# A change to a kernel

A Trainium2 kernel in raw Bass. Each change is traced through the code before it is run; then its result is given, and at the end why.

## The inputs

From the reference program:

~~~python
kernel_name = 'mk_flamingo_gated_d1_seqx_r4_d4fdd2'
~~~

The reference program's inputs, by name, type and shape:

~~~text
x: float32 [1, 2048, 256]
ctx_1024: float32 [1, 1601, 256]
g_xattn: float32 [1]
g_ffn: float32 [1]
L0_ffn_gate_w: float32 [256, 8]
L0_ffn_gate_b: float32 [8]
L0_ffn_expert_w: float32 [8, 256, 512]
L0_ffn_expert_b: float32 [8, 512]
L0_ffn_out_w: float32 [512, 256]
L0_ffn_out_b: float32 [256]
~~~

## The kernel

This version passes the check below. Parts that the changes do not touch are left out, as marked.

~~~python
from contextlib import ExitStack
import concourse.bass as bass
from concourse import mybir
ALU = mybir.AluOpType
ACT = mybir.ActivationFunctionType
F32 = mybir.dt.float32
F16 = mybir.dt.float16
I32 = mybir.dt.int32
AX_X = mybir.AxisListType.X
P = 128
BANK = 512
LN2 = 0.6931471805599453
PROB_SHIFT = 10 * LN2
CTX_SCALE = 2.0 ** 16
C_UNSCALE = 2.0 ** -16
W_SCALE = 2.0 ** 8
# ... lines 17 to 33 left out
):
    _, T, D = x.shape
    S = ctx_rows.shape[1]
    NE, H, _ = expert_wt.shape
    O = out_w.shape[1]
    NT = T // P
    NS = -(-S // P)
    NF = S // P
    REST = S - NF * P
    KD = D // P
# ... lines 44 to 51 stand in the diff
    NSL = NT + NE - 1
    ROW = D + 3
    R_RS, R_NMR, R_ID = D, D + 1, D + 2
    NOBODY = 1 << 20
    REGION = T + P
    EMPTY0 = NE * REGION
# ... lines 58 to 60 left out
    with ExitStack() as stack:
        def sb(name, shape, dt):
            return stack.enter_context(nc.sbuf_tensor(name, shape, dt))
# ... lines 64 to 67 left out
        xr_id = xr[:, :, :].bitcast(I32)[:, :, R_ID]
# ... lines 69 to 71 left out
        wT = prob[:, :, :].rearrange("p b t -> p (b t)").bitcast(F16).rearrange(
            "p (u s c d) -> p u s c d", u=WU, s=2, c=KH)
        yT_hi = sb("yT_hi", [P, KD, T], F16)
        yT_lo = sb("yT_lo", [P, KD, T], F16)
        fold_hi, fold_lo = yT_hi, yT_lo
        cT_hi = sb("cT_hi", [P, NS, D], F16)
        cT_lo = sb("cT_lo", [P, NS, D], F16)
        ctxn_hi, ctxn_lo = cT_hi, cT_lo
# ... lines 80 to 88 stand in the diff
        late = ctx[:, :, :].rearrange("p j d -> p (j d)")
        y2 = late[:, 0:4 * D].rearrange("p (b d) -> p b d", b=4)
        y2T = late[:, 4 * D:8 * D].bitcast(F16).rearrange("p (b s k t) -> p b s k t", b=4, s=2, k=KD)
        bias_f = late[0:NE, 8 * D:9 * D]
# ... lines 93 to 95 left out
        before = late[:, rest + NE * NT:rest + NE * (NT + NE)].rearrange("p (e f) -> p e f", e=NE)
# ... lines 97 to 99 left out
        empty = sb("empty", [P, ROW], F32)
        empty_id = empty[:, :].bitcast(I32)[:, R_ID:R_ID + 1]
        ow_hi = sb("ow_hi", [P, KH, O], F16)
        ow_lo = sb("ow_lo", [P, KH, O], F16)
        eb = sb("eb", [P, KH, NE], F32)
        eb_hi = sb("eb_hi", [P, KH, NE], F16)
        eb_lo = sb("eb_lo", [P, KH, NE], F16)
        ob = sb("ob", [NE, O], F32)
        gw = sb("gw", [P, KD, NE], F32)
        gw_hi = sb("gw_hi", [P, KD, NE], F16)
        gw_lo = sb("gw_lo", [P, KD, NE], F16)
        gb = sb("gb", [P, NE], F32)
        gates = sb("gates", [P, 2], F32)
        tgates = sb("tgates", [P, 2], F32)
        gscale = sb("gscale", [P, 3], F32)
        ctxn = sb("ctxn", [P, D], F32)
        ident = sb("ident", [P, P], F32)
        ones16 = sb("ones16", [P, P], F16)
        lower16 = sb("lower16", [P, P], F16)
        desc = sb("desc", [P, NE], F32)
        count_i = sb("count_i", [P, NSL], I32)
        first_i = sb("first_i", [P, NE], I32)
        where_i = sb("where_i", [P, NSL, NE], I32)
        first = sb("first", [P, NE], F32)
        where0 = sb("where0", [P, NSL, NE], F32)
        slots = sb("slots", [P, NSL], F32)
# ... lines 126 to 131 stand in the diff
        sd = sb("sd", [P, NT], F32)
        rs = sb("rs", [P, NT], F32)
        newt = sb("newt", [P, NT], F32)
        nmr = sb("nmr", [P, NT], F32)
        smax = sb("smax", [P, NS], F32)
        nbias = sb("nbias", [P, NS], F32)
# ... lines 138 to 141 left out
        bsd = sb("bsd", [P, 2], F32)
# ... lines 143 to 147 left out
        seen = sb("seen", [P, NT + 1, NE], F16)
# ... lines 149 to 153 left out
        slot_f = sb("slot_f", [P, NSL], F32)
        slot_off = sb("slot_off", [P, NSL], I32)
# ... lines 156 to 162 stand in the diff
        sorted_rows = nc.dram_tensor("sorted_rows", [NE * REGION + P, ROW], F32, kind="Internal").ap()
        def sems(text):
            return [sem(name) for name in text.split()]
        x_loaded = [sem(f"x_loaded{g}") for g in range(NX)]
        ctxT_loaded = [sem(f"ctxT_loaded{g}") for g in range(3)]
        ew_loaded = [sem(f"ew_loaded{w}") for w in range(WS)]
        slot_loaded = [sem(f"slot_loaded{s}") for s in range(NSL)]
        ctx_loaded, small_loaded, ow_loaded, bias_loaded, bias_spread = sems(
            "ctx_loaded small_loaded ow_loaded bias_loaded bias_spread")
        emptied, sorted_out, padded, out_stored = sems("emptied sorted_out padded out_stored")
        ident_zeroed, eps_ready, ident_ready, consts_ready, empty_ready, iota_done = sems(
            "ident_zeroed eps_ready ident_ready consts_ready empty_ready iota_done")
        stat6_done, stat2_done, sd_ready, rs_done, nmr_done, y_act, y_dve, y_pool = sems(
# ... lines 176 to 188 stand in the diff
        logits_ready, lg_done, lmax_done, wsel_done, wmax_done, onehot_ready, seen_ready = sems(
            "logits_ready lg_done lmax_done wsel_done wmax_done onehot_ready seen_ready")
        rank_ready, place_added, place_masked, place_ready = sems("rank_ready place_added place_masked place_ready")
        counts_ready, route_step, pad_row_ready, slot_off_ready, slot_row_ready = sems(
            "counts_ready route_step pad_row_ready slot_off_ready slot_row_ready")
        z_act, z_dve, zT_ready, zT_hi_done, zT_lo_done, o_ready, o_done = sems(
# ... lines 195 to 197 left out
        ctx_full = ctx_rows[:, 0:NF * P, :].rearrange("a (j p) d -> p (a j) d", p=P)
        ctx_rest = ctx_rows[0, NF * P:S, :]
        ctxT_view = ctx_cols.rearrange("(k p) s -> p k s", p=P)
        CT_CUTS = (0, 2 * P, 8 * P, S)
        def group_io(n):
# ... lines 203 to 208 stand in the diff
            sp.dma_start(xt[:, 0:XG, :], x_view[:, 0:XG, :]).then_inc(x_loaded[0], 16)
            for g in range(1, NX):
                sp.dma_start(xt[:, XG * g:XG * (g + 1), :], x_view[:, XG * g:XG * (g + 1), :]).then_inc(x_loaded[g], 16)
            for g in range(1, 3):
                a, b = CT_CUTS[g:g + 2]
                sp.dma_start(ctxT[:, :, a:b], ctxT_view[:, :, a:b]).then_inc(ctxT_loaded[g], 16)
            sp.dma_start(ow, out_w.rearrange("(c p) o -> p c o", p=P)).then_inc(ow_loaded, 16)
# ... lines 216 to 221 left out
            for e in range(NE):
                if e >= WS:
                    sp.wait_ge(wT_lo_done, KD * (e - WS + 1))
                sp.dma_start(ew[:, e % WS, :, :], expert_wt[e].rearrange("(c p) d -> p c d", p=P)).then_inc(ew_loaded[e % WS], 16)
            sp.wait_ge(bias_step, 4)
            sp.wait_ge(c_ready, NT)
            for h in range(2):
# ... lines 229 to 239 stand in the diff
                row = nc.sync.value_load(slot_row[0:1, s:s + 1], min_val=0, max_val=EMPTY0)
                sp.dma_start(srt[:, s, :], sorted_rows[bass.ds(row, P), :]).then_inc(slot_loaded[s], 16)
            sp.wait_ge(out_stored, 16 * NSL)
        @block.gpsimd
        def _(pool):
            nc.gpsimd.memset(eps[:, :], EPS).then_inc(eps_ready, 1)
            nc.gpsimd.memset(ident[:, :], 0.0).then_inc(ident_zeroed, 1)
            pool.wait_ge(ident_zeroed, 1)
            nc.gpsimd.affine_select(out=ident[:, :], in_=ident[:, :], compare_op=ALU.not_equal, fill=1.0,
                                    base=0, pattern=[[-1, P]], channel_multiplier=1).then_inc(ident_ready, 1)
            def split_columns(j, r):
                hi, lo = [t[:, j, :].rearrange("p (k c) -> p k c", k=KD)[:, :, 0:r] for t in (cT_hi, cT_lo)]
                src = ctxT[:, :, j * P:j * P + r]
                nc.gpsimd.tensor_copy(hi, src).then_inc(cT_hi_done, 1)
                pool.wait_ge(cT_hi_done, j + 1)
                nc.gpsimd.tensor_tensor(lo, src, hi, ALU.subtract).then_inc(cT_ready, 1)
# ... lines 256 to 263 left out
            split_columns(1, P)
            pool.wait_ge(ctxT_loaded[1], 16)
            for g in range(1, NX):
                norm_tile(g)
                split_columns(g + 1, P)
# ... lines 269 to 298 stand in the diff
                pool.wait_ge(ctxn_done, j + 1)
                nc.gpsimd.tensor_copy(hi, ctxn[0:r, :]).then_inc(ctxn_hi_done, 1)
                pool.wait_ge(ctxn_hi_done, j + 1)
                nc.gpsimd.tensor_tensor(lo, ctxn[0:r, :], hi, ALU.subtract).then_inc(ctxn_ready, 1)
                pool.wait_ge(p_hi_ready, j + 1)
# ... lines 304 to 314 stand in the diff
                                             xr[:, i, :], None).then_inc(sorted_out, 16)
            for s in range(NSL):
                pool.wait_ge(o_done, s + 1)
                nc.gpsimd.indirect_dma_start(out_rows, bass.IndirectOffsetOnAxis(ap=srt_id[:, s, R_ID:R_ID + 1], axis=0),
                                             srt[:, s, 0:D], None, bounds_check=T - 1, oob_is_err=False).then_inc(out_stored, 16)
        @block.scalar
        def _(act):
            act.dma_start(ctxT[:, :, 0:CT_CUTS[1]], ctxT_view[:, :, 0:CT_CUTS[1]]).then_inc(ctxT_loaded[0], 16)
            act.dma_start(gates[:, 0:1], g_xattn.rearrange("(a b) -> a b", a=1).broadcast_to([P, 1])).then_inc(small_loaded, 16)
            act.dma_start(gates[:, 1:2], g_ffn.rearrange("(a b) -> a b", a=1).broadcast_to([P, 1])).then_inc(small_loaded, 16)
            act.dma_start(gw[:, :, :], gate_w.rearrange("(k p) e -> p k e", p=P)).then_inc(small_loaded, 16)
# ... lines 326 to 332 stand in the diff
                                     bias=eps[:, 0:1]).then_inc(sd_ready, 1)
            def norm_tiles(g):
                act.wait_ge(nmr_done, g + 1)
                for i in range(XG * g, XG * g + 2):
                    nc.scalar.activation(ynorm[:, i, :], xt[:, i, :], ACT.Identity, bias=nmr[:, i:i + 1],
                                         scale=rs[:, i:i + 1]).then_inc(y_act, 1)
            def group_high(n):
                src, (hi, _) = group_io(n)
# ... lines 341 to 355 stand in the diff
                act.wait_ge(nbias_ready, j + 1)
                if not below(j, 2):
                    act.wait_ge(p_lo_ready, j - 1)
                    act.wait_ge(p_lo_pool_ready, j - 1)
                nc.scalar.activation(prob[0:r, b, :], ps[0:r, 4 * b:4 * b + 4, :].rearrange("p a c -> p (a c)"), ACT.Exp,
                                     bias=nbias[0:r, bass.ds(j, 1)], accum_out=zsum[0:r, bass.ds(j, 1)]).then_inc(exp_done, 1)
                act.wait_ge(exp_done, j + 1)
                nc.scalar.activation(p_hi[0:r, bass.ds(j, 1), :].rearrange("p a t -> p (a t)"), prob[0:r, b, :],
# ... lines 364 to 389 stand in the diff
                if not below(i, 2):
                    act.wait_ge(logits_ready, i - 1)
                nc.scalar.activation(y2T[:, b, 0, :, :], ps[:, T_BANKS[0], 0:D].rearrange("p (k t) -> p k t", k=KD),
                                     ACT.Copy).then_inc(y2T_hi_done, 1)
# ... lines 394 to 405 left out
            def step(s, u):
                y2T_out(s - 1, 1 - u)
                norm2(s, u)
            norm2(0, 0)
            for s in (1, 2, 3):
                for n in range((s - 1) * 3, min(s * 3, WU)):
                    weight_hi(n)
                step(s, s % 2)
# ... lines 414 to 424 stand in the diff
                if s >= 4:
                    act.wait_ge(zT_ready, s - 3)
                nc.scalar.activation(y2[:, s % 4, :], srt[:, s, 0:D], ACT.Identity, bias=srt[:, s, R_NMR:R_NMR + 1],
                                     scale=srt[:, s, R_RS:R_RS + 1]).then_inc(z_act, 1)
            def slot_hi(s):
                act.wait_ge(zT_ready, s + 1)
                if s >= 4:
                    act.wait_ge(o_ready, s - 3)
# ... lines 433 to 441 stand in the diff
        def _(dve):
# ... lines 443 to 446 left out
            def scale(g):
# ... lines 448 to 506 left out
            def split_prob(j, b, r):
# ... lines 508 to 513 left out
                nc.vector.tensor_scalar(ctxn[0:r, :], ctx[0:r, c, :].rearrange("p a d -> p (a d)"), rz[0:r, c],
                                        gscale[0:r, 0:1], ALU.mult, ALU.mult).then_inc(ctxn_done, 1)
                dve.wait_ge(p_hi_ready, j + 1)
                nc.vector.tensor_tensor(p_lo[0:r, c, 0:POOL_T].rearrange("p a t -> p (a t)"), prob[0:r, b, 0:POOL_T],
                                        p_hi[0:r, c, 0:POOL_T].rearrange("p a t -> p (a t)"), ALU.subtract).then_inc(p_lo_ready, 1)
            row_max(0, 0, P)
# ... lines 520 to 531 stand in the diff
                split_prob(j - 1, 1, P)
                row_max(j + 1, 1, P)
                split_prob(j, 0, P)
# ... lines 535 to 556 stand in the diff
                dve.wait_ge(bias_step, 2)
                nc.vector.tensor_copy(bias_hl[:, 0, :], bias_f).then_inc(bias_step, 1)
                dve.wait_ge(bias_step, 3)
                nc.vector.tensor_tensor(bias_hl[:, 1, :], bias_f, bias_hl[:, 0, :], ALU.subtract).then_inc(bias_step, 1)
            def choose(i):
# ... lines 562 to 583 left out
            def place_add(i):
                dve.wait_ge(rank_ready, i + 1)
                nc.vector.tensor_tensor(placing[:, :], rank_ps, first[:, :], ALU.add).then_inc(place_added, 1)
            def place_mask(i):
                dve.wait_ge(place_added, i + 1)
                nc.vector.tensor_tensor(placing[:, :], placing[:, :], onehot[:, bass.ds(i, 1), :].rearrange("p a e -> p (a e)"),
                                        ALU.mult).then_inc(place_masked, 1)
            def place_sum(i):
                dve.wait_ge(place_masked, i + 1)
                with nc.allow_low_precision(reason="small whole numbers"):
                    nc.vector.tensor_reduce(place[:, bass.ds(i, 1)], placing[:, :], AX_X, ALU.add).then_inc(place_ready, 1)
# ... lines 595 to 616 left out
            def route():
                step = [0]
                def done(ins):
                    step[0] += 1
                    ins.then_inc(route_step, 1)
                    dve.wait_ge(route_step, step[0])
                dve.wait_ge(counts_ready, 1)
                nc.vector.tensor_tensor(pad_row[:, :], count_ps, first[:, :], ALU.add).then_inc(pad_row_ready, 1)
                done(nc.vector.tensor_tensor(full, count_ps.unsqueeze(2).broadcast_to([P, NE, NT]),
                                             thr[:, :].unsqueeze(1).broadcast_to([P, NE, NT]), ALU.is_gt))
                done(nc.vector.tensor_reduce(tiles[:, :], full, AX_X, ALU.add))
# ... lines 628 to 633 stand in the diff
                                        ALU.is_le).then_inc(route_step, 1)
                done(nc.vector.scalar_tensor_tensor(out=where, in0=start[:, :].unsqueeze(1).broadcast_to([P, NSL, NE]),
# ... lines 636 to 649 stand in the diff
                if not below(s, 2):
                    choose(s - 2)
                if not below(s, 1):
                    y2T_low(s - 1, 1 - u)
# ... lines 654 to 682 stand in the diff
                    dve.wait_ge(zT_ready, s - 3)
                nc.vector.tensor_scalar(y2[:, s % 4, :], srt[:, s, 0:D], srt[:, s, R_RS:R_RS + 1], srt[:, s, R_NMR:R_NMR + 1],
                                        ALU.mult, ALU.add).then_inc(z_dve, 1)
            def slot_lo(s):
                dve.wait_ge(zT_hi_done, s + 1)
                nc.vector.tensor_tensor(y2T[:, s % 4, 1, :, :], ps[:, T_BANKS[s % 2], 0:D].rearrange("p (k t) -> p k t", k=KD),
                                        y2T[:, s % 4, 0, :, :], ALU.subtract).then_inc(zT_lo_done, 1)
            def slot_sum(s):
                dve.wait_ge(o_ready, s + 1)
                if s % 2 == 0:
                    dve.wait_ge(z_act, s // 2 + 1)
# ... lines 694 to 701 stand in the diff
                    slot_sum(s - 1)
            slot_sum(NSL - 1)
        @block.tensor
        def _(pe):
            def transposes(n):
                bank = ps[:, 6 + n % 2, :]
                if n >= 2:
                    pe.wait_ge(tr_hi_done, n - 1)
                    pe.wait_ge(tr_lo_done, n - 1)
                g = n // 2
                if n % 2 == 0:
                    pe.wait_ge(y_act, 2 * g + 2)
                else:
                    pe.wait_ge(y_dve, g + 1)
                    pe.wait_ge(y_pool, g + 1)
                for k in range(KD):
                    for h in range(2):
                        ins = nc.tensor.transpose(bank[:, (2 * k + h) * P:(2 * k + h + 1) * P],
                                                  ynorm[:, 2 * n + h, k * P:(k + 1) * P], ident[:, :])
                ins.then_inc(tr_ready, 1)
# ... lines 722 to 737 left out
            def first_scores(j, c):
                pe.wait_ge(tr_hi_done, NG if j == 1 and c >= 2 else 2 * c + 2)
                pe.wait_ge(tr_lo_done, NG if j == 1 and c >= 2 else 2 * c + 2)
                pe.wait_ge(cT_ready, j + 1)
                ins = score_products(j, j, P, [c])
                if c == NC - 1:
                    ins.then_inc(scores_ready, 1)
# ... lines 745 to 757 stand in the diff
            first_scores(1, 3)
            with pe.Fori(1, NF // 2) as h:
                scores(2 * h, 0, P)
                scores(2 * h + 1, 1, P)
# ... lines 762 to 773 stand in the diff
            def bias_products():
# ... lines 775 to 781 stand in the diff
            def attend(i, b, tiles):
                if 0 in tiles and not below(i, 2):
                    pe.wait_ge(x1_done, i - 1)
                for j in tiles:
                    r = P if j < NF else REST
                    for m, (left, right) in enumerate(((p_hi, ctxn_hi), (p_hi, ctxn_lo), (p_lo, ctxn_hi))):
                        ins = nc.tensor.matmul(ps[:, C_BANKS[b], 0:D], left[0:r, j, bass.ds(i * P, P)], right[0:r, j, :],
                                               start=j == 0 and m == 0, stop=j == NS - 1 and m == 2)
                if NS - 1 in tiles:
                    ins.then_inc(c_ready, 1)
            def y2_transposes(i, b):
                pe.wait_ge(y2_ready, i + 1)
                if not below(i, 1):
                    pe.wait_ge(y2T_lo_done, i)
                for k in range(KD):
                    ins = nc.tensor.transpose(ps[:, T_BANKS[0], k * P:(k + 1) * P], y2[:, b, k * P:(k + 1) * P], ident[:, :])
                ins.then_inc(y2T_ready, 1)
            def logits(i, b):
                pe.wait_ge(y2T_lo_done, i + 1)
                if not below(i, 1):
                    pe.wait_ge(lg_done, i)
                m = 0
                for k in range(KD):
                    for part, other in ((0, gw_hi), (0, gw_lo), (1, gw_hi)):
                        ins = nc.tensor.matmul(logits_ps, y2T[:, b, part, k, :], other[:, k, :], start=m == 0, stop=m == 3 * KD - 1)
                        m += 1
                ins.then_inc(logits_ready, 1)
            def ranks(i):
# ... lines 810 to 823 stand in the diff
            pe.wait_ge(w_ready, 4)
# ... lines 825 to 834 left out
            attend(1, 1, range(EARLY, NS))
            def step(s, u):
                attend(s, u, range(4))
                logits(s - 2, u)
                attend(s, u, range(4, 10))
# ... lines 840 to 847 stand in the diff
                step(2 * h + 1, 1)
# ... lines 849 to 868 stand in the diff
                    pe.wait_ge(zT_lo_done, s - 1)
                for k in range(KD):
# ... lines 871 to 877 stand in the diff
                nc.tensor.matmul(dst, ones16[0:2, :], bias2[:, bass.ds(off, O)], start=True, stop=False)
                pe.wait_ge(zT_lo_done, s + 1)
                m = 0
                for k in range(KD):
                    for part, other in ((0, fold_hi), (0, fold_lo), (1, fold_hi)):
                        ins = nc.tensor.matmul(dst, y2T[:, s % 4, part, k, :], other[:, k, bass.ds(off, O)],
# ... lines 884 to 891 stand in the diff
_INS = [('x', None), ('ctx_1024', None), ('ctx_1024', (2, 1, 0)), ('g_xattn', None), ('g_ffn', None), ('L0_ffn_gate_w', None),
# ... lines 893 to 919 left out
~~~

## The check

Each version is built for the chip and then run in the instruction-level simulator with its race detector on. The run must end, and the outputs must be finite and agree with the reference within bounds. A version can fail by a data race, a semaphore race, a deadlock, NaN or inf, wrong values, a read of memory that it has not written, or a refusal by the build. The simulator fills memory that was never written with NaN and refuses most reads of bytes that still belong to an earlier tile. The race detector takes semaphore waits and drains, with what follows from them, as order. Queue order serves between TensorE's matmuls and transposes, except in the row-tile case below; on another engine it does not order a compute instruction's write after an earlier compute instruction's read, whatever the distance. It also counts as data races, when nothing orders them, two engines on one PSUM bank and 32-partition quadrant, reads included; two matmuls from different row tiles of one tiling mode into one bank and quadrant; and two Pool instructions in which different Q7 cores both read or both write the same 16 partitions, the cores being counted from each operand's start partition. A wait on an engine's compute instruction covers its earlier compute instructions. Most reads of SBUF or PSUM bytes last written under another tensor's name are refused, padding included.

## Change 1, to the kernel above

~~~diff
--- before.py
+++ after.py
@@ -44,8 +44,8 @@
     KH = H // P
     NC = T // BANK
     WS = 3
-    WU = 8
     NU = NE * KD
+    WU = NU // 2
     XG = 4
     NX = NT // XG
     POOL_T = T - BANK
@@ -80,9 +80,11 @@
         p_hi = sb("p_hi", [P, NS, T], F16)
         p_lo = sb("p_lo", [P, NS, T], F16)
         ow = p_lo[:, NF, :].bitcast(F32).rearrange("p (c o) -> p c o", c=KH)
+        wT_late = [p[:, NF - KH:NF, :] for p in (p_hi, p_lo)]
         srt = p_lo[:, :, :].rearrange("p j t -> p (j t)")[:, 0:NSL * ROW * 2].bitcast(F32).rearrange("p (s w) -> p s w", w=ROW)
         srt_id = p_lo[:, :, :].rearrange("p j t -> p (j t)")[:, 0:NSL * ROW * 2].bitcast(I32).rearrange("p (s w) -> p s w", w=ROW)
         bias2 = p_hi[0:2, 0, 0:NE * O]
+        assert NSL * ROW * 2 <= (NF - KH) * T and WU <= NT
         stage = sb("stage", [P, KD * S], F32)
         ctxT = stage[:, :].rearrange("p (k s) -> p k s", k=KD)
         ew = stage[:, 0:WS * KH * D].rearrange("p (w c d) -> p w c d", w=WS, c=KH)
@@ -126,6 +128,7 @@
         thr = sb("thr", [P, NT], F32)
         earlier = sb("earlier", [P, NE, NE], F32)
         eps = sb("eps", [P, 1], F32)
+        spare = sb("spare", [P, 2], F32)
         held = sb("held", [P, 1], F32)
         stat6 = sb("stat6", [P, NT, 6], F32)
         stat2 = sb("stat2", [P, NT, 2], F32)
@@ -156,7 +159,7 @@
         slot_row = sb("slot_row", [P, NSL], I32)
         pad_row = sb("pad_row", [P, NE], I32)
         ps = stack.enter_context(nc.psum_tensor("ps", [P, 8, BANK], F32))
-        C_BANKS, FOLD_BANKS, T_BANKS, G_BANK, R_BANK = (7, 5), (2, 3), (6, 0), 1, 4
+        C_BANKS, FOLD_BANKS, T_BANKS, G_BANK, R_BANK, BIAS_BANK = (7, 5), (2, 3, 4), (6, 0), 1, 0, 4
         logits_ps = ps[:, G_BANK, 0:NE]
         rank_ps = ps[:, R_BANK, 0:NE]
         count_ps = ps[:, R_BANK, NE:2 * NE]
@@ -176,13 +179,13 @@
             "stat6_done stat2_done sd_ready rs_done nmr_done y_act y_dve y_pool")
         tr_ready, tr_hi_done, tr_lo_done, cT_hi_done, cT_ready = sems(
             "tr_ready tr_hi_done tr_lo_done cT_hi_done cT_ready")
-        tanh_done, gscale_ready, w_hi_done, w_ready = sems("tanh_done gscale_ready w_hi_done w_ready")
+        tanh_done, gscale_ready, w_scaled, w_hi_done, w_ready = sems("tanh_done gscale_ready w_scaled w_hi_done w_ready")
         scores_ready, smax_done, nbias_ready, exp_done, p_hi_ready, p_lo_ready, p_lo_pool_ready = sems(
             "scores_ready smax_done nbias_ready exp_done p_hi_ready p_lo_ready p_lo_pool_ready")
         rz_ready, ctxn_done, ctxn_hi_done, ctxn_ready = sems("rz_ready ctxn_done ctxn_hi_done ctxn_ready")
         bias_acc, bias_step = sems("bias_acc bias_step")
-        wT_hi_done, wT_lo_done, fold_ready, fold_hi_done, fold_lo_done = sems(
-            "wT_hi_done wT_lo_done fold_ready fold_hi_done fold_lo_done")
+        wT_scaled, wT_hi_done, wT_lo_done, fold_ready, fold_hi_done, fold_lo_done = sems(
+            "wT_scaled wT_hi_done wT_lo_done fold_ready fold_hi_done fold_lo_done")
         c_ready, x1_done, b6_done, b2_done, bsd_ready, brs_done, bnmr_ready = sems(
             "c_ready x1_done b6_done b2_done bsd_ready brs_done bnmr_ready")
         y2_ready, y2T_ready, y2T_hi_done, y2T_lo_done = sems("y2_ready y2T_ready y2T_hi_done y2T_lo_done")
@@ -203,6 +206,8 @@
             src = ps[:, 6 + n % 2, :].rearrange("p (k c) -> p k c", k=KD)
             return src, [t[:, :, 2 * n * P:2 * (n + 1) * P] for t in (yT_hi, yT_lo)]
         NG = NT // 2
+        def weights(n, part):
+            return wT[:, n, part, :, :] if n < WU else wT_late[part][:, :, (n - WU) * P:(n - WU + 1) * P]
         block = stack.enter_context(nc.Block())
         @block.sync
         def _(sp):
@@ -229,11 +234,11 @@
                 sp.dma_start(bias2[h:h + 1, :].rearrange("a (e o) -> a e o", e=NE),
                              bias_hl[:, h, :]).then_inc(bias_spread, 16)
             sp.wait_ge(pad_row_ready, 1)
-            sp.wait_ge(sorted_out, 16 * NT)
             for e in range(NE):
                 row = nc.sync.value_load(pad_row[0:1, e:e + 1], min_val=e * REGION, max_val=e * REGION + T)
                 sp.dma_start(sorted_rows[bass.ds(row, P), :], empty[:, :]).then_inc(padded, 16)
             sp.wait_ge(slot_row_ready, 1)
+            sp.wait_ge(sorted_out, 16 * NT)
             sp.wait_ge(padded, 16 * NE)
             sp.wait_ge(emptied, 16)
             for s in range(NSL):
@@ -269,30 +274,8 @@
             for j in range(NX + 1, 8):
                 split_columns(j, P)
             pool.wait_ge(ctxT_loaded[2], 16)
-            for j in range(8, NS):
-                split_columns(j, P if j < NF else REST)
-            nc.gpsimd.memset(empty[:, :], 0.0).then_inc(empty_ready, 1)
-            pool.wait_ge(empty_ready, 1)
-            nc.gpsimd.memset(empty_id, NOBODY).then_inc(empty_ready, 1)
-            nc.gpsimd.memset(ones16[:, :], 1.0).then_inc(iota_done, 1)
-            nc.gpsimd.memset(lower16[:, :], 1.0).then_inc(iota_done, 1)
-            nc.gpsimd.memset(earlier[:, :, :], 1.0).then_inc(iota_done, 1)
-            nc.gpsimd.iota(count_i[:, :], pattern=[[1, NSL]], base=0, channel_multiplier=0).then_inc(iota_done, 1)
-            nc.gpsimd.iota(first_i[:, :], pattern=[[REGION, NE]], base=0, channel_multiplier=0).then_inc(iota_done, 1)
-            nc.gpsimd.iota(where_i[:, :, :], pattern=[[P, NSL], [REGION, NE]], base=-EMPTY0, channel_multiplier=0).then_inc(iota_done, 1)
-            pool.wait_ge(iota_done, 6)
-            nc.gpsimd.affine_select(out=lower16[:, :], in_=lower16[:, :], compare_op=ALU.is_gt, fill=0.0,
-                                    base=0, pattern=[[1, P]], channel_multiplier=-1).then_inc(consts_ready, 1)
-            nc.gpsimd.affine_select(out=earlier[:, :, :], in_=earlier[:, :, :], compare_op=ALU.is_gt, fill=0.0,
-                                    base=0, pattern=[[1, NE], [-1, NE]], channel_multiplier=0).then_inc(consts_ready, 1)
-            nc.gpsimd.tensor_copy(slots[:, :], count_i[:, :]).then_inc(consts_ready, 1)
-            nc.gpsimd.tensor_scalar(thr[:, :], count_i[:, 0:NT], float(P), None, ALU.mult).then_inc(consts_ready, 1)
-            nc.gpsimd.tensor_copy(first[:, :], first_i[:, :]).then_inc(consts_ready, 1)
-            nc.gpsimd.tensor_copy(where0[:, :, :], where_i[:, :, :]).then_inc(consts_ready, 1)
-            nc.gpsimd.memset(seen[:, 0, :], 0.0).then_inc(consts_ready, 1)
-            for e in range(NE):
-                nc.gpsimd.memset(desc[:, e:e + 1], float(NE - e)).then_inc(consts_ready, 1)
-            nc.gpsimd.iota(xr_id, pattern=[[1, NT]], base=0, channel_multiplier=NT).then_inc(consts_ready, 1)
+            split_columns(8, P)
+            split_columns(9, P)
             def normalise_context(j, b, r):
                 hi = ctxn_hi[0:r, bass.ds(j, 1), :].rearrange("p a d -> p (a d)")
                 lo = ctxn_lo[0:r, bass.ds(j, 1), :].rearrange("p a d -> p (a d)")
@@ -304,11 +287,72 @@
                 nc.gpsimd.tensor_tensor(p_lo[0:r, bass.ds(j, 1), POOL_T:T].rearrange("p a t -> p (a t)"), prob[0:r, b, POOL_T:T],
                                         p_hi[0:r, bass.ds(j, 1), POOL_T:T].rearrange("p a t -> p (a t)"),
                                         ALU.subtract).then_inc(p_lo_pool_ready, 1)
-            with pool.Fori(0, NF // 2) as h:
+            def constants():
+                nc.gpsimd.memset(empty[:, :], 0.0).then_inc(empty_ready, 1)
+                pool.wait_ge(empty_ready, 1)
+                nc.gpsimd.memset(empty_id, NOBODY).then_inc(empty_ready, 1)
+                nc.gpsimd.memset(ones16[:, :], 1.0).then_inc(iota_done, 1)
+                nc.gpsimd.memset(lower16[:, :], 1.0).then_inc(iota_done, 1)
+                nc.gpsimd.memset(earlier[:, :, :], 1.0).then_inc(iota_done, 1)
+                nc.gpsimd.iota(count_i[:, :], pattern=[[1, NSL]], base=0, channel_multiplier=0).then_inc(iota_done, 1)
+                nc.gpsimd.iota(first_i[:, :], pattern=[[REGION, NE]], base=0, channel_multiplier=0).then_inc(iota_done, 1)
+                nc.gpsimd.iota(where_i[:, :, :], pattern=[[P, NSL], [REGION, NE]], base=-EMPTY0, channel_multiplier=0).then_inc(iota_done, 1)
+                pool.wait_ge(iota_done, 6)
+                nc.gpsimd.affine_select(out=lower16[:, :], in_=lower16[:, :], compare_op=ALU.is_gt, fill=0.0,
+                                        base=0, pattern=[[1, P]], channel_multiplier=-1).then_inc(consts_ready, 1)
+                nc.gpsimd.affine_select(out=earlier[:, :, :], in_=earlier[:, :, :], compare_op=ALU.is_gt, fill=0.0,
+                                        base=0, pattern=[[1, NE], [-1, NE]], channel_multiplier=0).then_inc(consts_ready, 1)
+                nc.gpsimd.tensor_copy(slots[:, :], count_i[:, :]).then_inc(consts_ready, 1)
+                nc.gpsimd.tensor_scalar(thr[:, :], count_i[:, 0:NT], float(P), None, ALU.mult).then_inc(consts_ready, 1)
+                nc.gpsimd.tensor_copy(first[:, :], first_i[:, :]).then_inc(consts_ready, 1)
+                nc.gpsimd.tensor_copy(where0[:, :, :], where_i[:, :, :]).then_inc(consts_ready, 1)
+                nc.gpsimd.memset(seen[:, 0, :], 0.0).then_inc(consts_ready, 1)
+                for e in range(NE):
+                    nc.gpsimd.memset(desc[:, e:e + 1], float(NE - e)).then_inc(consts_ready, 1)
+                nc.gpsimd.iota(xr_id, pattern=[[1, NT]], base=0, channel_multiplier=NT).then_inc(consts_ready, 1)
+            def split_small_weights():
+                pool.wait_ge(ow_loaded, 16)
+                pool.wait_ge(small_loaded, 80)
+                for n, (whole, hi, lo) in enumerate(((ow, ow_hi[:, :, :], ow_lo[:, :, :]), (eb[:, :, :], eb_hi[:, :, :], eb_lo[:, :, :]),
+                                                     (gw[:, :, :], gw_hi[:, :, :], gw_lo[:, :, :]))):
+                    nc.gpsimd.tensor_scalar(whole, whole, W_SCALE, None, ALU.mult).then_inc(w_scaled, 1)
+                    pool.wait_ge(w_scaled, n + 1)
+                    nc.gpsimd.tensor_copy(hi, whole).then_inc(w_hi_done, 1)
+                    pool.wait_ge(w_hi_done, n + 1)
+                    nc.gpsimd.tensor_tensor(lo, whole, hi, ALU.subtract).then_inc(w_ready, 1)
+                nc.gpsimd.tensor_scalar(gb[:, :], gb[:, :], W_SCALE, None, ALU.mult).then_inc(w_ready, 1)
+            normalise_context(0, 0, P)
+            normalise_context(1, 1, P)
+            split_columns(10, P)
+            split_columns(11, P)
+            normalise_context(2, 0, P)
+            split_columns(NF, REST)
+            normalise_context(3, 1, P)
+            constants()
+            normalise_context(4, 0, P)
+            normalise_context(5, 1, P)
+            split_small_weights()
+            with pool.Fori(3, NF // 2) as h:
                 normalise_context(2 * h, 0, P)
                 normalise_context(2 * h + 1, 1, P)
             normalise_context(NF, 0, REST)
+            def weight_parts(n):
+                e, k = n // KD, n % KD
+                unit = ew[:, e % WS, :, k * P:(k + 1) * P]
+                if n < WU:
+                    pool.wait_ge(wT_hi_done, n + 1)
+                else:
+                    pool.wait_ge(ew_loaded[e % WS], 16 * (e // WS + 1))
+                    pool.wait_ge(c_ready, n - WU + 1)
+                nc.gpsimd.tensor_scalar(unit, unit, W_SCALE, None, ALU.mult).then_inc(wT_scaled, 1)
+                pool.wait_ge(wT_scaled, n + 1)
+                if n >= WU:
+                    nc.gpsimd.tensor_copy(weights(n, 0), unit).then_inc(wT_hi_done, 1)
+                    pool.wait_ge(wT_hi_done, n + 1)
+                nc.gpsimd.tensor_tensor(weights(n, 1), unit, weights(n, 0), ALU.subtract).then_inc(wT_lo_done, 1)
             for i in range(NT):
+                for n in range(KD * i, min(KD * (i + 1), NU)):
+                    weight_parts(n)
                 pool.wait_ge(place_ready, i + 1)
                 pool.wait_ge(bnmr_ready, i + 1)
                 nc.gpsimd.indirect_dma_start(sorted_rows, bass.IndirectOffsetOnAxis(ap=place[:, i:i + 1], axis=0),
@@ -326,7 +370,7 @@
             act.dma_start(gb[:, :], gate_b.rearrange("(a e) -> a e", a=1).broadcast_to([P, NE])).then_inc(small_loaded, 16)
             act.dma_start(eb[:, :, :], expert_bt.rearrange("(c p) e -> p c e", p=P)).then_inc(small_loaded, 16)
             act.wait_ge(eps_ready, 1)
-            nc.scalar.activation(bsd[:, 0:1], eps[:, 0:1], ACT.Sqrt)
+            nc.scalar.activation(spare[:, 0:1], eps[:, 0:1], ACT.Sqrt)
             def root(g):
                 act.wait_ge(stat2_done, XG * (g + 1))
                 nc.scalar.activation(sd[:, XG * g:XG * (g + 1)], stat2[:, XG * g:XG * (g + 1), 1], ACT.Sqrt,
@@ -341,15 +385,15 @@
                 act.wait_ge(tr_ready, n + 1)
                 nc.scalar.activation(hi, src, ACT.Copy).then_inc(tr_hi_done, 1)
             root(0)
+            norm_tiles(0)
+            root(1)
             for g in range(NX):
-                norm_tiles(g)
+                group_high(2 * g)
+                group_high(2 * g + 1)
+                if g + 2 < NX:
+                    root(g + 2)
                 if g + 1 < NX:
-                    root(g + 1)
-                if g:
-                    group_high(2 * g - 2)
-                    group_high(2 * g - 1)
-            group_high(NG - 2)
-            group_high(NG - 1)
+                    norm_tiles(g + 1)
             act.wait_ge(small_loaded, 80)
             nc.scalar.activation(tgates[:, :], gates[:, :], ACT.Tanh).then_inc(tanh_done, 1)
             def softmax(j, b, r):
@@ -364,26 +408,21 @@
                                      ACT.Copy).then_inc(p_hi_ready, 1)
             softmax(0, 0, P)
             softmax(1, 1, P)
-            act.wait_ge(ow_loaded, 16)
-            nc.scalar.activation(ow_hi[:, :, :], ow, ACT.Copy, scale=W_SCALE).then_inc(w_hi_done, 1)
-            nc.scalar.activation(eb_hi[:, :, :], eb[:, :, :], ACT.Copy, scale=W_SCALE).then_inc(w_hi_done, 1)
-            nc.scalar.activation(gw_hi[:, :, :], gw[:, :, :], ACT.Copy, scale=W_SCALE).then_inc(w_hi_done, 1)
             with act.Fori(1, NF // 2) as h:
                 softmax(2 * h, 0, P)
                 softmax(2 * h + 1, 1, P)
             act.wait_ge(w_ready, 3)
             softmax(NF, 0, REST)
+            nc.scalar.activation(spare[:, 1:2], eps[:, 0:1], ACT.Sqrt)
             def weight_hi(n):
                 e, k = n // KD, n % KD
                 act.wait_ge(ew_loaded[e % WS], 16 * (e // WS + 1))
-                if n >= WU:
-                    act.wait_ge(fold_ready, n - WU + 1)
-                nc.scalar.activation(wT[:, n % WU, 0, :, :], ew[:, e % WS, :, k * P:(k + 1) * P], ACT.Copy,
+                nc.scalar.activation(weights(n, 0), ew[:, e % WS, :, k * P:(k + 1) * P], ACT.Copy,
                                      scale=W_SCALE).then_inc(wT_hi_done, 1)
             def fold_hi_copy(n):
                 e, k = n // KD, n % KD
                 act.wait_ge(fold_ready, n + 1)
-                nc.scalar.activation(fold_hi[:, k, e * O:(e + 1) * O], ps[:, FOLD_BANKS[n % 2], 0:O], ACT.Copy,
+                nc.scalar.activation(fold_hi[:, k, e * O:(e + 1) * O], ps[:, FOLD_BANKS[n % 3], 0:O], ACT.Copy,
                                      scale=gscale[:, 1:2]).then_inc(fold_hi_done, 1)
             def y2T_out(i, b):
                 act.wait_ge(y2T_ready, i + 1)
@@ -414,11 +453,10 @@
             with act.Fori(2, NT // 2) as h:
                 step(2 * h, 0)
                 step(2 * h + 1, 1)
-            fold_hi_copy(0)
+            for n in range(3):
+                fold_hi_copy(n)
             y2T_out(NT - 1, 1)
-            for n in range(1, NU):
-                if n + WU - 1 < NU:
-                    weight_hi(n + WU - 1)
+            for n in range(3, NU - 1):
                 fold_hi_copy(n)
             def slot_norm(s):
                 act.wait_ge(slot_loaded[s], 16)
@@ -433,9 +471,12 @@
                 nc.scalar.activation(y2T[:, s % 4, 0, :, :], ps[:, T_BANKS[s % 2], 0:D].rearrange("p (k t) -> p k t", k=KD),
                                      ACT.Copy).then_inc(zT_hi_done, 1)
             slot_norm(0)
+            slot_hi(0)
             slot_norm(2)
+            fold_hi_copy(NU - 1)
             for s in range(NSL):
-                slot_hi(s)
+                if s:
+                    slot_hi(s)
                 if s % 2 == 0 and s + 4 < NSL:
                     slot_norm(s + 4)
         @block.vector
@@ -520,12 +561,6 @@
             row_max(1, 1, P)
             dve.wait_ge(ctx_loaded, 32)
             split_prob(0, 0, P)
-            for n, (part, whole, hi) in enumerate(((ow_lo[:, :, :], ow, ow_hi[:, :, :]), (eb_lo[:, :, :], eb[:, :, :], eb_hi[:, :, :]),
-                                                   (gw_lo[:, :, :], gw[:, :, :], gw_hi[:, :, :]))):
-                dve.wait_ge(w_hi_done, n + 1)
-                nc.vector.scalar_tensor_tensor(out=part, in0=whole, scalar=W_SCALE, in1=hi, op0=ALU.mult,
-                                               op1=ALU.subtract).then_inc(w_ready, 1)
-            nc.vector.tensor_scalar(gb[:, :], gb[:, :], W_SCALE, None, ALU.mult).then_inc(w_ready, 1)
             with dve.Fori(1, NF // 2) as h:
                 j = 2 * h
                 row_max(j, 0, P)
@@ -535,22 +570,16 @@
             row_max(NF, 0, REST)
             split_prob(NF - 1, 1, P)
             split_prob(NF, 0, REST)
-            def weight_lo(n):
-                e, k = n // KD, n % KD
-                dve.wait_ge(wT_hi_done, n + 1)
-                nc.vector.scalar_tensor_tensor(out=wT[:, n % WU, 1, :, :], in0=ew[:, e % WS, :, k * P:(k + 1) * P],
-                                               scalar=W_SCALE, in1=wT[:, n % WU, 0, :, :], op0=ALU.mult,
-                                               op1=ALU.subtract).then_inc(wT_lo_done, 1)
             def fold_lo_part(n):
                 e, k = n // KD, n % KD
                 dve.wait_ge(fold_hi_done, n + 1)
                 w = slice(e * O, (e + 1) * O)
-                nc.vector.scalar_tensor_tensor(out=fold_lo[:, k, w], in0=ps[:, FOLD_BANKS[n % 2], 0:O], scalar=gscale[:, 1:2],
+                nc.vector.scalar_tensor_tensor(out=fold_lo[:, k, w], in0=ps[:, FOLD_BANKS[n % 3], 0:O], scalar=gscale[:, 1:2],
                                                in1=fold_hi[:, k, w], op0=ALU.mult, op1=ALU.subtract).then_inc(fold_lo_done, 1)
             def folded_bias():
                 dve.wait_ge(bias_acc, 1)
                 dve.wait_ge(bias_loaded, 16)
-                nc.vector.scalar_tensor_tensor(out=bias_f, in0=ps[0:NE, R_BANK, 0:O], scalar=C_UNSCALE, in1=ob[:, :],
+                nc.vector.scalar_tensor_tensor(out=bias_f, in0=ps[0:NE, BIAS_BANK, 0:O], scalar=C_UNSCALE, in1=ob[:, :],
                                                op0=ALU.mult, op1=ALU.add).then_inc(bias_step, 1)
                 dve.wait_ge(bias_step, 1)
                 nc.vector.tensor_scalar(bias_f, bias_f, gscale[0:NE, 2:3], None, ALU.mult).then_inc(bias_step, 1)
@@ -628,6 +657,7 @@
                 done(nc.vector.tensor_tensor(before, tiles[:, :].unsqueeze(1).broadcast_to([P, NE, NE]), earlier[:, :, :], ALU.mult))
                 done(nc.vector.tensor_reduce(start[:, :], before, AX_X, ALU.add))
                 done(nc.vector.tensor_tensor(end[:, :], start[:, :], tiles[:, :], ALU.add))
+                fold_lo_part(6)
                 per_slot = slots[:, :].unsqueeze(2).broadcast_to([P, NSL, NE])
                 done(nc.vector.tensor_tensor(ended, end[:, :].unsqueeze(1).broadcast_to([P, NSL, NE]), per_slot, ALU.is_le))
                 nc.vector.tensor_tensor(begun, start[:, :].unsqueeze(1).broadcast_to([P, NSL, NE]), per_slot,
@@ -636,14 +666,18 @@
                                                     scalar=-float(P), in1=where0[:, :, :], op0=ALU.mult, op1=ALU.add))
                 step[0] += 1
                 dve.wait_ge(route_step, step[0])
+                fold_lo_part(7)
+                fold_lo_part(8)
                 done(nc.vector.tensor_tensor(begun, begun, ended, ALU.subtract))
                 done(nc.vector.tensor_tensor(where, where, begun, ALU.mult))
                 done(nc.vector.tensor_reduce(slot_f[:, :], where, AX_X, ALU.add))
                 nc.vector.tensor_scalar(slot_row[:, :], slot_f[:, :], float(EMPTY0), None, ALU.add).then_inc(slot_row_ready, 1)
+                fold_lo_part(9)
                 dve.wait_ge(slot_row_ready, 1)
                 done(nc.vector.tensor_reduce(slot_f[:, :], ended, AX_X, ALU.add))
                 nc.vector.tensor_scalar(slot_off[:, :], slot_f[:, :], float(NE - 1), float(O), ALU.min,
                                         ALU.mult).then_inc(slot_off_ready, 1)
+                fold_lo_part(10)
             dve.wait_ge(consts_ready, 16)
             dve.wait_ge(w_ready, 4)
             def step(s, u):
@@ -654,29 +688,26 @@
                 residual(s, u)
                 residual_scale(s, u)
             step(0, 0)
-            for s in (1, 2, 3):
-                for n in range((s - 1) * 3, min(s * 3, WU)):
-                    weight_lo(n)
-                if s == 2:
-                    folded_bias()
-                step(s, s % 2)
+            step(1, 1)
+            step(2, 0)
+            folded_bias()
+            step(3, 1)
             with dve.Fori(2, NT // 2) as h:
                 step(2 * h, 0)
                 step(2 * h + 1, 1)
             choose(NT - 2)
-            fold_lo_part(0)
+            for n in range(3):
+                fold_lo_part(n)
             y2T_low(NT - 1, 1)
-            for n in range(1, NU):
-                if n + WU - 1 < NU:
-                    weight_lo(n + WU - 1)
+            choose(NT - 1)
+            for n in range(3, 6):
                 fold_lo_part(n)
-                if n == 1:
-                    choose(NT - 1)
-                if n == 3:
-                    place_add(NT - 1)
-                    place_mask(NT - 1)
-                    place_sum(NT - 1)
-                    route()
+            place_add(NT - 1)
+            place_mask(NT - 1)
+            place_sum(NT - 1)
+            route()
+            for n in range(11, NU - 1):
+                fold_lo_part(n)
             def slot_norm(s):
                 dve.wait_ge(slot_loaded[s], 16)
                 if s >= 4:
@@ -694,8 +725,11 @@
                 nc.vector.scalar_tensor_tensor(out=srt[:, s, 0:D], in0=ps[:, C_BANKS[s % 2], 0:O], scalar=OUT_UNSCALE,
                                                in1=srt[:, s, 0:D], op0=ALU.mult, op1=ALU.add).then_inc(o_done, 1)
             slot_norm(1)
+            slot_lo(0)
+            fold_lo_part(NU - 1)
             for s in range(NSL):
-                slot_lo(s)
+                if s:
+                    slot_lo(s)
                 if s % 2 == 0 and s + 3 < NSL:
                     slot_norm(s + 3)
                 if s:
@@ -745,13 +779,16 @@
             pe.wait_ge(ident_ready, 1)
             transposes(0)
             transposes(1)
-            for c in (0, 1):
-                transposes(2 * c + 2)
-                transposes(2 * c + 3)
-                first_scores(0, c)
-                first_scores(1, c)
+            transposes(2)
+            transposes(3)
+            first_scores(0, 0)
+            first_scores(1, 0)
+            transposes(4)
+            transposes(5)
+            first_scores(0, 1)
             transposes(6)
             transposes(7)
+            first_scores(1, 1)
             first_scores(0, 2)
             first_scores(0, 3)
             first_scores(1, 2)
@@ -762,12 +799,12 @@
             scores(NF, 0, REST)
             def fold_products(n):
                 pe.wait_ge(wT_lo_done, n + 1)
-                if n >= 2:
-                    pe.wait_ge(fold_lo_done, n - 1)
+                if n >= 3:
+                    pe.wait_ge(fold_lo_done, n - 2)
                 m = 0
                 for c in range(KH):
                     for part, other in ((0, ow_hi), (0, ow_lo), (1, ow_hi)):
-                        ins = nc.tensor.matmul(ps[:, FOLD_BANKS[n % 2], 0:O], wT[:, n % WU, part, c, :], other[:, c, :],
+                        ins = nc.tensor.matmul(ps[:, FOLD_BANKS[n % 3], 0:O], weights(n, part)[:, c, :], other[:, c, :],
                                                start=m == 0, stop=m == 3 * KH - 1)
                         m += 1
                 ins.then_inc(fold_ready, 1)
@@ -775,7 +812,7 @@
                 m = 0
                 for c in range(KH):
                     for part, other in ((eb_hi, ow_hi), (eb_hi, ow_lo), (eb_lo, ow_hi)):
-                        ins = nc.tensor.matmul(ps[0:NE, R_BANK, 0:O], part[:, c, :], other[:, c, :],
+                        ins = nc.tensor.matmul(ps[0:NE, BIAS_BANK, 0:O], part[:, c, :], other[:, c, :],
                                                start=m == 0, stop=m == 3 * KH - 1)
                         m += 1
                 ins.then_inc(bias_acc, 1)
@@ -810,14 +847,12 @@
                 pe.wait_ge(seen_ready, i + 1)
                 if not below(i, 1):
                     pe.wait_ge(place_added, i)
-                else:
-                    pe.wait_ge(bias_step, 1)
                 nc.tensor.matmul(rank_ps, lower16[:, :], onehot[:, bass.ds(i, 1), :].rearrange("p a e -> p (a e)"),
                                  start=True, stop=False)
                 nc.tensor.matmul(rank_ps, ones16[:, :], seen[:, bass.ds(i, 1), :].rearrange("p a e -> p (a e)"),
                                  start=False, stop=True).then_inc(rank_ready, 1)
             def counts():
-                pe.wait_ge(place_added, NT)
+                pe.wait_ge(seen_ready, NT)
                 nc.tensor.matmul(count_ps, ones16[:, :], seen[:, NT, :], start=True, stop=True).then_inc(counts_ready, 1)
             EARLY = NF - 1
             pe.wait_ge(exp_done, NF)
@@ -840,8 +875,13 @@
                 y2_transposes(s - 1, 1 - u)
                 attend(s, u, range(10, NS))
                 ranks(s - 2)
+            attend(2, 0, range(4))
             y2_transposes(0, 0)
-            step(2, 0)
+            attend(2, 0, range(4, 10))
+            logits(0, 0)
+            y2_transposes(1, 1)
+            attend(2, 0, range(10, NS))
+            ranks(0)
             step(3, 1)
             with pe.Fori(2, NT // 2) as h:
                 step(2 * h, 0)
@@ -849,20 +889,18 @@
             fold_products(0)
             logits(NT - 2, 0)
             fold_products(1)
+            ranks(NT - 2)
+            pe.wait_ge(bias_step, 1)
+            fold_products(2)
             y2_transposes(NT - 1, 1)
-            ranks(NT - 2)
-            fold_products(2)
+            fold_products(3)
             logits(NT - 1, 1)
-            fold_products(3)
+            fold_products(4)
+            fold_products(5)
             ranks(NT - 1)
-            for n in range(4, NU):
+            counts()
+            for n in range(6, NU - 1):
                 fold_products(n)
-                if n == 4:
-                    counts()
-            pe.wait_ge(fold_hi_done, NU)
-            pe.wait_ge(fold_lo_done, NU)
-            pe.wait_ge(bias_spread, 32)
-            pe.wait_ge(slot_off_ready, 1)
             def slot_transposes(s):
                 pe.wait_ge(z_dve if s % 2 else z_act, s // 2 + 1)
                 if s >= 2:
@@ -871,7 +909,7 @@
                     ins = nc.tensor.transpose(ps[:, T_BANKS[s % 2], k * P:(k + 1) * P], y2[:, s % 4, k * P:(k + 1) * P], ident[:, :])
                 ins.then_inc(zT_ready, 1)
             def slot_products(s):
-                off = nc.tensor.value_load(slot_off[0:1, s:s + 1], min_val=0, max_val=(NE - 1) * O)
+                off = offsets[s]
                 if s >= 2:
                     pe.wait_ge(o_done, s - 1)
                 dst = ps[:, C_BANKS[s % 2], 0:O]
@@ -884,8 +922,17 @@
                                                start=False, stop=m == 3 * KD - 1)
                         m += 1
                 ins.then_inc(o_ready, 1)
+            pe.wait_ge(slot_off_ready, 1)
             slot_transposes(0)
-            for s in range(1, NSL):
+            slot_transposes(1)
+            fold_products(NU - 1)
+            _, offsets = nc.values_load_multi_w_load_instructions(slot_off[0:1, :], engines=[mybir.EngineType.PE], min_val=0,
+                                                                  max_val=(NE - 1) * O)
+            pe.wait_ge(fold_hi_done, NU)
+            pe.wait_ge(fold_lo_done, NU)
+            pe.wait_ge(bias_spread, 32)
+            slot_products(0)
+            for s in range(2, NSL):
                 slot_transposes(s)
                 slot_products(s - 1)
             slot_products(NSL - 1)
~~~

### Trace

1. The diff, hunk by hunk.
- `WU = NU // 2`, formerly 8.
- `wT_late` views blocks `NF-KH:NF` of `p_hi` and `p_lo`; an assert is added.
- `spare`, 8 bytes per partition.
- Banks: FOLD becomes (2,3,4), R_BANK moves 4 to 0, BIAS_BANK is 4.
- Semaphores `w_scaled` and `wT_scaled`; helper `weights(n, part)`.
- SP: the `sorted_out` wait moves below the pad DMAs.
- Pool: constants move in between context blocks; it gains the small-weight split and `weight_parts`.
- ACT: `spare` targets, new norm/group order, `weight_hi` only for the first units, fold copies over 3 banks, `slot_hi(0)` early.
- DVE: `weight_lo` and small splits removed; `fold_lo_part` spread into `route()`; `slot_lo(0)` early.
- PE: transposes reordered, fold over 3 banks, `ranks` loses its `bias_step` wait, `counts` waits `seen_ready` instead of `place_added`, step 2 unrolled, slot offsets loaded together.

2. Sizes. Eight `transposes` calls and NG = NT//2 give NT = 16, T = 2048. A bank of 512 holds 2*KD*128, so KD = 2, D = 256. `consts_ready` reaches 7 + NE + 1 = 16, so NE = 8 and NU = 16; WU is 8 as before. The printed `split_columns(11, P)` followed by `split_columns(NF, REST)` fits NF = 12. `prob` as 8192 F16 gives KH = 4. NSL = 23, ROW = 259. The assert compares 23*259*2 = 11914 with 8*2048 = 16384, and 8 <= 16: it holds.

3. Does a late weight overwrite probabilities still in use? Unit n = 8 writes columns 0:128 of blocks 8..11, read by `attend(0)`. Pool waits `c_ready, n - WU + 1` = 1. Unit 15 writes columns 896:1024 after `c_ready` 8. `c_ready` is raised by the last product of each token tile, so those columns are free. `srt` ends at element 11914, inside block 5, and `ow` is block 12; neither meets blocks 8..11.

4. Can `wT_hi_done` be met by the wrong engine? ACT makes 8 increments for n = 0..7; Pool's first is n = 8, after it waited for 8 at n = 7. For n < WU Pool scales `unit` in place only after `wT_hi_done, n + 1`, so ACT's read of that unit is finished. SP reloads for e = 3 after `wT_lo_done` 2, which Pool reaches at i = 0 before any `place_ready` wait. ACT's units 6 and 7 need that load, so no cycle forms. SP's e = 7 needs `wT_lo_done` 10, reached at i = 4 with `c_ready` 2.

5. The small weights: `whole` is scaled, waited on with `w_scaled`, copied, waited on with `w_hi_done`, then subtracted. ACT waits `w_ready` 3 before `softmax(NF, ...)`, so `ow` is read out before `p_lo[NF]` is written. All are SBUF operands, legal for Pool. PE and DVE still wait `w_ready` 4.

6. Early ACT/PE order: `group_high(1)` needs `transposes(1)`, which needs only `norm_tiles(0)` and the DVE and Pool parts. `transposes(4)` needs `norm_tiles(2)`, behind `group_high(3)`, and PE has issued transposes 2 and 3 by then. `transposes(6)` needs `norm_tiles(3)`, behind `group_high(5)`, again already issued. No circle.

7. Pool order: `normalise_context(0)` and `(1)` sit before `split_columns(10)`. They need softmax 0 and 1, whose scores use blocks 0 and 1 of `cT`. Scores reach block 9 with what is already split. Nothing waits backwards.

8. Bank 4: `bias_products` writes it and `folded_bias` reads it before the first `bias_step` increment. `fold_products(2)` is the first fold there, and `pe.wait_ge(bias_step, 1)` stands right before it. Later folds reuse a bank after `fold_lo_done, n - 2`, and DVE's part follows ACT's by `fold_hi_done`. That rotation is ordered.

9. Bank 0: score reads by ACT end before `ranks(0)`, since `seen_ready` 1 follows from logits, which follow from `y2T_hi_done`, which ACT raises after its last softmax. The other user, `slot_transposes(1)`, comes after `slot_off_ready`, hence after every DVE read of bank 0 in `route()`.

10. What separates `rank_ps` and `count_ps` inside bank 0? They are columns 0:8 and 8:16 of one bank, all 128 partitions. PE issues `ranks(15)`, whose last matmul raises `rank_ready` to 16, then `counts()`, which now has `pe.wait_ge(seen_ready, NT)`. `ranks(15)` already waited for `seen_ready, i + 1` = 16, so this wait holds nothing back. `counts` can write bank 0 as soon as the rank matmuls are through.

11. On DVE the reader is `place_add(15)`: `dve.wait_ge(rank_ready, i + 1)` then `tensor_tensor(placing, rank_ps, first, ALU.add).then_inc(place_added, 1)`. Is it ordered before `counts`? PE's last wait on `place_added` is in `ranks(15)`, for 15, which covers `place_add(14)` only. Is it ordered after `counts`? DVE's earlier waits are for folds up to 5, all issued before `ranks(15)`, and `rank_ready` 16 precedes the count matmul. The wait on `counts_ready` comes only inside `route()`. So neither direction exists: a TensorE write and a VectorE read share one bank and all quadrants. The Trainium skill's PSUM page says that disjoint columns do not help, because guarding is by bank × quadrant and a collision raises an error. The removed `place_added, NT` wait was the edge.

12. The moved `sorted_out` wait: pads go to `[row, row+128)` with row = e*REGION + count, while token rows lie below row; REGION = T + 128 keeps the pad inside its region. The actual bytes are disjoint, and the slot loads still wait for both. How broadly an indirect write is counted is not shown.

13. The tail: `slot_off_ready` needs `fold_lo_part(10)` at most behind it, and PE has issued folds to 14. ACT's `slot_hi(0)` and DVE's `slot_lo(0)` precede fold 15, while PE does both slot transposes before fold 15; `slot_norm(1)` on DVE comes first. No hang is found.

14. Weighing: deadlock, space and values show no fault in the printed lines. The unordered pair of step 11 is present on every schedule, with the rank read and count write close in time. The pad move of step 12 would, at worst, be the same kind. Forecast: the race detector reports a PSUM bank conflict between the count matmul and `place_add(NT - 1)`.

Verdict before the run: it fails with a data race (chance of passing: 5 in 100).

### Result

The version failed with a data race.

~~~text
PsumBankConflict: PSUM bank conflict (core 0): DVE READ(ps) and the earlier PE WRITE(ps) both use PSUM bank 0, partitions 0-31, and nothing orders them: the earlier instruction is PE instruction #1213 and engine DVE is only synchronized with PE instructions through #1212.
Prior Instruction I-3006 :  PE Matmult wait:S[seen_ready]>=16 out=[dt.float32@ps_set+8:[[4096, 128], [1, 8]]] in=[dt.float16@seen_set+128:[[136, 128], [1, 8]], dt.float16@ones16_set:[[128, 128], [1, 128]]] start_tensor_calc=True stop_tensor_calc=True tile_size=(128, 128) tile_position=(0, 0)  update:S[counts_ready]++1
Current Instruction I-1888 : DVE TensorTensor wait:S[rank_ready]>=16 out=[dt.float32@placing_set:[[8, 128], [1, 8]]] in=[dt.float32@ps_set:[[4096, 128], [1, 8]], dt.float32@first_set:[[8, 128], [1, 8]]] op=AluOpType.add  update:S[place_added]++1
~~~

## Trying a fix

Step 11 found it: I-3006, PE #1213, is the count matmul, I-1888 is `place_add(NT - 1)`, both in bank 0, and PE is known to DVE only through #1212, the rank matmul. The repair here orders `counts()` after that read, as `place_added` at `NT` does.

~~~diff
--- before.py
+++ after.py
@@ -853,5 +853,5 @@
                                  start=False, stop=True).then_inc(rank_ready, 1)
             def counts():
-                pe.wait_ge(seen_ready, NT)
+                pe.wait_ge(place_added, NT)
                 nc.tensor.matmul(count_ps, ones16[:, :], seen[:, NT, :], start=True, stop=True).then_inc(counts_ready, 1)
             EARLY = NF - 1
~~~

The sixteenth `place_added` follows `rank_ready` 16 and so `seen_ready` 16, so the new wait covers both. No circle forms: before `place_add(NT - 1)` DVE needs folds only up to 5, and PE issues those before `counts()`. The risk is a hidden fault: the pad DMAs now run beside the indirect scatters into `sorted_rows`, and the detector may count a scatter over the whole tensor. That doubt keeps the chance moderate. Chance of passing: 68 in 100.

The patched version passed the check.

The run confirms that the pair is ordered and that nothing else fails the check; the patched version was not run on a chip. The patch cures the fault by restoring the one wait. It gives up the change's earlier release of `counts()`, so the count matmul cannot overlap `place_add(NT - 1)`. The scatter doubt in the forecast did not come true in the checker.

## Why change 1 failed

The deciding rule, from the check and the Trainium skill's PSUM page, is that two engines may not use one bank and quadrant unordered. In the first kernel rank and count shared a bank too, and `counts()` waited for `place_added` 16. On a chip (not run) the page gives an error status and wrong data if the accesses overlap.

The trace in hindsight. The forecast was right, and by the real cause. Steps 10 and 11 decided it. Step 12 left open how widely an indirect write is counted. The patched version keeps the moved `sorted_out` wait, so the checker accepts it. Its pass also bears out steps 3 to 9, for the checker only. Steps 3, 7 and 9 lean partly on left-out lines such as the loads and the DVE reads of scores.

To carry over. When a wait before a PSUM write is exchanged for an earlier one, list every other engine's read and write in the same bank and quadrants, other columns included, and check that each is still ordered before or after the PSUM write. A wait already met by the preceding instruction on the queue orders nothing new.
